# A change to a kernel

A Trainium2 kernel in Tile for eight cores. Each change is traced through the code before it is run; then its result is given, and at the end why.

## The reference

~~~python
import numpy as np
import jax
import jax.numpy as jnp
def _softmax(x, axis=-1):
    return jax.nn.softmax(x, axis=axis)
def _gelu(x):
    return jax.nn.gelu(x, approximate=True)
def _silu(x):
    return jax.nn.silu(x)
def _sigmoid(x):
    return jax.nn.sigmoid(x)
def _layernorm(x, axis=-1, eps=1e-05):
    m = jnp.mean(x, axis=axis, keepdims=True)
    v = jnp.var(x, axis=axis, keepdims=True)
    return (x - m) / jnp.sqrt(v + eps)
def _scatter_add(tgt, idx, src, axis=0):
    return tgt.at[idx].add(src)
def _segment_sum(src, seg, n):
    return jax.ops.segment_sum(src, seg, n)
kernel_name = 'mk_seq_postln_d1_jaxref_r8_ef3ef9'
def setup_float32(seed: int=0):
    np.random.seed(seed)
    _w = jnp.asarray
    def _L0_attn_setup():
        import jax, jax.numpy as jnp
        import numpy as np
        HIDDEN = 512
        NHQ = 32
        NHKV = 8
        HEAD_DIM = HIDDEN // NHQ
        THETA = 10000.0
        def _rope(x, theta_base):
            b, h, s, d = x.shape
            inv_freq = 1.0 / theta_base ** (jnp.arange(0, d, 2, dtype=jnp.float32)[:d // 2] / d)
            freqs = jnp.arange(s, dtype=jnp.float32)[:, None] * inv_freq[None, :]
            cos = jnp.cos(freqs).astype(x.dtype)
            sin = jnp.sin(freqs).astype(x.dtype)
            x1, x2 = (x[..., :d // 2], x[..., d // 2:])
            return jnp.concatenate([x1 * cos - x2 * sin, x2 * cos + x1 * sin], axis=-1)
        key = jax.random.key(0)
        ks = jax.random.split(key, 5)
        std = 1.0 / np.sqrt(HIDDEN)
        x = jax.random.normal(ks[0], (2, 256, HIDDEN), dtype=jnp.float32)
        Wq = jax.random.normal(ks[1], (HIDDEN, HIDDEN), dtype=jnp.float32) * std
        Wk = jax.random.normal(ks[2], (HIDDEN, NHKV * HEAD_DIM), dtype=jnp.float32) * std
        Wv = jax.random.normal(ks[3], (HIDDEN, NHKV * HEAD_DIM), dtype=jnp.float32) * std
        Wo = jax.random.normal(ks[4], (HIDDEN, HIDDEN), dtype=jnp.float32) * std
        return {'x': x, 'Wq': Wq, 'Wk': Wk, 'Wv': Wv, 'Wo': Wo}
    _L0_attn_in = _L0_attn_setup()
    def _L0_ffn_setup():
        import jax, jax.numpy as jnp
        import numpy as np
        TOP_K = 2
        key = jax.random.key(0)
        k0, k1, k2 = jax.random.split(key, 3)
        B, S, D, H, E = (4, 256, 512, 512, 8)
        sc = 1.0 / np.sqrt(D).astype(np.float32)
        x = jax.random.normal(k0, (B, S, D), dtype=jnp.float32)
        W_gate = jax.random.normal(k1, (D, E), dtype=jnp.float32) * sc
        b_gate = jnp.zeros((E,), dtype=jnp.float32)
        W_e = jax.random.normal(k2, (E, D, H), dtype=jnp.float32) * sc
        b_e = jnp.zeros((E, H), dtype=jnp.float32)
        return {'x': x, 'W_gate': W_gate, 'b_gate': b_gate, 'W_e': W_e, 'b_e': b_e}
    _L0_ffn_in = _L0_ffn_setup()
    _d = {'L0_attn_x': _L0_attn_in['x'], 'L0_attn_Wq': _L0_attn_in['Wq'], 'L0_attn_Wk': _L0_attn_in['Wk'], 'L0_attn_Wv': _L0_attn_in['Wv'], 'L0_attn_Wo': _L0_attn_in['Wo'], 'L0_ffn_W_gate': _L0_ffn_in['W_gate'], 'L0_ffn_b_gate': _L0_ffn_in['b_gate'], 'L0_ffn_W_e': _L0_ffn_in['W_e'], 'L0_ffn_b_e': _L0_ffn_in['b_e']}
    _x0 = _d['L0_attn_x']
    _d['L0_attn_x'] = jax.random.normal(jax.random.fold_in(jax.random.key(0), 1), (2, 1024, 512), dtype=_x0.dtype)
    del _x0
    return _d
def reference_float32(L0_attn_x, L0_attn_Wq, L0_attn_Wk, L0_attn_Wv, L0_attn_Wo, L0_ffn_W_gate, L0_ffn_b_gate, L0_ffn_W_e, L0_ffn_b_e):
    def _L0_attn_ref(x, Wq, Wk, Wv, Wo):
        import jax, jax.numpy as jnp
        import numpy as np
        HIDDEN = 512
        NHQ = 32
        NHKV = 8
        HEAD_DIM = HIDDEN // NHQ
        THETA = 10000.0
        def _rope(x, theta_base):
            b, h, s, d = x.shape
            inv_freq = 1.0 / theta_base ** (jnp.arange(0, d, 2, dtype=jnp.float32)[:d // 2] / d)
            freqs = jnp.arange(s, dtype=jnp.float32)[:, None] * inv_freq[None, :]
            cos = jnp.cos(freqs).astype(x.dtype)
            sin = jnp.sin(freqs).astype(x.dtype)
            x1, x2 = (x[..., :d // 2], x[..., d // 2:])
            return jnp.concatenate([x1 * cos - x2 * sin, x2 * cos + x1 * sin], axis=-1)
        b, s, _ = x.shape
        q_per_kv = NHQ // NHKV
        q = (x @ Wq).reshape(b, s, NHQ, HEAD_DIM).transpose(0, 2, 1, 3)
        k = (x @ Wk).reshape(b, s, NHKV, HEAD_DIM).transpose(0, 2, 1, 3)
        v = (x @ Wv).reshape(b, s, NHKV, HEAD_DIM).transpose(0, 2, 1, 3)
        q = _rope(q, THETA)
        k = _rope(k, THETA)
        qg = q.reshape(b, NHKV, q_per_kv, s, HEAD_DIM)
        scores = jnp.einsum('bkgqd,bkmd->bkgqm', qg, k) / np.sqrt(HEAD_DIM)
        causal = jnp.tril(jnp.ones((s, s), dtype=bool))
        scores = jnp.where(causal, scores, -jnp.inf)
        attn = jax.nn.softmax(scores, axis=-1)
        out = jnp.einsum('bkgqm,bkmd->bkgqd', attn, v)
        out = out.reshape(b, NHQ, s, HEAD_DIM).transpose(0, 2, 1, 3).reshape(b, s, HIDDEN)
        return out @ Wo
    def _L0_ffn_ref(x, W_gate, b_gate, W_e, b_e):
        import jax, jax.numpy as jnp
        import numpy as np
        TOP_K = 2
        logits = x @ W_gate + b_gate
        _, top_idx = jax.lax.top_k(logits, TOP_K)
        y_all = jax.nn.relu(jnp.einsum('bsd,edh->bseh', x, W_e) + b_e)
        y = jnp.take_along_axis(y_all, top_idx[..., None], axis=2)
        return y.mean(axis=2)
    x = L0_attn_x
    x = _layernorm(x + _L0_attn_ref(x, L0_attn_Wq, L0_attn_Wk, L0_attn_Wv, L0_attn_Wo), axis=-1)
    x = _layernorm(x + _L0_ffn_ref(x, L0_ffn_W_gate, L0_ffn_b_gate, L0_ffn_W_e, L0_ffn_b_e), axis=-1)
    return x
_drawn_inputs = setup_float32
def setup_float32(seed=0):
    import zlib
    import numpy as np
    out = dict(_drawn_inputs(seed))
    spreads = {'L0_ffn_b_gate': (0.0, 0.1), 'L0_ffn_b_e': (0.0, 0.1)}
    factors = {}
    for name, (base, spread) in spreads.items():
        noise = np.random.default_rng([zlib.crc32(name.encode()), seed]).standard_normal(out[name].shape)
        drawn = base * np.exp(spread * noise) if base else spread * noise
        out[name] = jnp.asarray(drawn.astype(out[name].dtype))
    for name, factor in factors.items():
        out[name] = (out[name] * factor).astype(out[name].dtype)
    return out
def setup_inputs():
    return {k: jnp.asarray(v).astype(jnp.bfloat16) for k, v in setup_float32(0).items()}
def reference(**inputs):
    out = reference_float32(**{k: v.astype(jnp.float32) for k, v in inputs.items()})
    return jax.tree.map(lambda v: v.astype(jnp.bfloat16), out)
~~~

## The kernel

This version passes the check below.

~~~python
from contextlib import ExitStack
import ml_dtypes
import numpy as np
import concourse.bass as bass
from concourse import mybir
from concourse.libnrt import PhysicalAddress, get_dma_mask_from_physical, logical_to_physical_core_id
BF = mybir.dt.bfloat16
F32 = mybir.dt.float32
F16 = mybir.dt.float16
ALU = mybir.AluOpType
ACTF = mybir.ActivationFunctionType
ENG = mybir.EngineType
AX = mybir.AxisListType
S, D, NH, NKV, HD, E = 1024, 512, 32, 8, 16, 8
P = 128
def input_shard_spec():
    return {"L0_attn_x": ("core_a", None, None)}
def _tables():
    inv = 1.0 / 10000.0 ** (np.arange(0, HD, 2, dtype=np.float32) / HD)
    fr = np.arange(S, dtype=np.float32)[:, None] * inv[None, :]
    cos, sin = np.cos(fr), np.sin(fr)
    cosf = np.concatenate([cos, cos], 1)
    sinf = np.concatenate([-sin, sin], 1)
    c = np.arange(256)
    kt = np.zeros((5, P, 256), np.float32)
    for i in range(5):
        tok = 4 * c + i if i < 4 else 4 * (32 * (c // 128) + c % 32) + c % 128 // 32
        for j in range(4):
            kt[i, 32 * j:32 * j + 16] = cosf[tok].T
            kt[i, 32 * j + 16:32 * j + 32] = sinf[tok].T
    qt = np.zeros((4, P, 2, 32), np.float32)
    for i in range(4):
        t = 4 * (128 * np.arange(2)[None, :] + np.arange(128)[:, None]) + i
        qt[i, :, :, :16] = cosf[t]
        qt[i, :, :, 16:] = sinf[t]
    m, j, r, g = np.ogrid[:64, :2, :4, :32]
    tm = np.stack([np.where(4 * (32 * j + g) + r <= 4 * m + i, 0.0, -1e30).reshape(64, 256) for i in range(4)])
    mk = np.zeros((4, P, 32), np.float32)
    for i in range(4):
        for r in range(4):
            for g in range(32):
                mk[i, 32 * r + g] = (4 * g + r <= 4 * np.arange(32) + i)
    return kt, qt.reshape(4, P, 64), mk, tm
def kernel(tc, ins, outs):
    nc = tc.nc
    x, out = ins["L0_attn_x"], outs[0]
    Wq, Wk, Wv, Wo = (ins["L0_attn_" + n] for n in ("Wq", "Wk", "Wv", "Wo"))
    Wg, bg, We, be = (ins["L0_ffn_" + n] for n in ("W_gate", "b_gate", "W_e", "b_e"))
    kt_np, qt_np, mk_np, tm_np = _tables()
    bfnp = ml_dtypes.bfloat16
    ktab_d = nc.inline_tensor(kt_np.astype(np.float16), name="ktab")
    qtab_d = nc.inline_tensor(qt_np.astype(np.float32), name="qtab")
    mask_d = nc.inline_tensor(mk_np.astype(bfnp), name="cmask")
    tmask_d = nc.inline_tensor(tm_np.astype(bfnp), name="tmaskd")
    nbe_d = nc.dram_tensor("nbe_dram", [E, D], BF)
    pid = nc.partition_id()
    ii = pid & 3
    b4 = pid & 4
    with ExitStack() as st:
        cst = st.enter_context(tc.sbuf_pool(name="cst", bufs=1))
        wk2 = st.enter_context(tc.sbuf_pool(name="wk2", bufs=2))
        ppool = st.enter_context(tc.sbuf_pool(name="pp", bufs=6))
        rpool = st.enter_context(tc.sbuf_pool(name="rp", bufs=6))
        psO = st.enter_context(tc.psum_pool(name="psO", bufs=1))
        psM = st.enter_context(tc.psum_pool(name="psM", bufs=3))
        st_ps = st.enter_context(ExitStack())
        pz = {"s": st_ps.enter_context(tc.psum_pool(name="psS", bufs=2))}
        idf = cst.tile([P, P + 64], BF, name="ident_sb")
        ident = idf[:, 0:P]
        fold = idf[:, P:P + 64]
        x_sb = cst.tile([64, 4, D], BF, name="x_sb")
        Wk_sb = cst.tile([P, 4, 128], BF, name="Wk_sb")
        Wv_sb = cst.tile([P, 4, 128], BF, name="Wv_sb")
        Wq_sb = cst.tile([P, 4, D], BF, name="Wq_sb")
        ktab = cst.tile([P, 2, 256], F16, name="ktab_sb")
        qtab = cst.tile([P, 2, 32], F32, name="qtab_sb")
        mask = cst.tile([P, 32], BF, name="mask_sb")
        xo = cst.tile([P, 2, D], BF, name="xo")
        ones = cst.tile([P, P], BF, name="ones")
        Wo_sb = cst.tile([P, 4, D], BF, name="Wo_sb")
        Wg_sb = cst.tile([P, 4, E], BF, name="Wg_sb")
        We_sb = cst.tile([P, E, 4, D], BF, name="We_sb")
        bgb = cst.tile([P, E], BF, name="bgb")
        bE = cst.tile([E, D], BF, name="bE")
        nbE = cst.tile([E, D], BF, name="nbE")
        nb2 = cst.tile([P, 4, D], BF, name="nb2")
        warm = cst.tile([P, 512], BF, name="warm")
        scr = cst.tile([P, 1], F32, name="scr")
        mhalf = cst.tile([P, 1], F32, name="mhalf")
        half = cst.tile([P, 1], F32, name="half")
        epsc = cst.tile([P, 1], F32, name="epsc")
        nc.vector.memset(warm[:], 0.0)
        nc.vector.memset(mhalf[:], -0.5)
        xon = x.rearrange("o (t p r) d -> t p (o r) d", t=2, p=P, r=4)
        Wqv = Wq.rearrange("(p k) n -> p k n", p=P)
        def load(eng, *which):
            for w in which:
                eng.dma_start(out=dmas[w][0], in_=dmas[w][1])
        dmas = dict(
            x=(x_sb[:].rearrange("p r d -> p (r d)"), x.rearrange("o (p r) d -> p (o r) d", r=4)[0:64]),
            Wk=(Wk_sb[:], Wk.rearrange("(p k) n -> p k n", p=P)),
            xo0=(xo[:, 0:1], xon[0][:, bass.ds(ii, 1), :]), xo1=(xo[:, 1:2], xon[1][:, bass.ds(ii, 1), :]),
            Wq0=(Wq_sb[:, :, 0:256], Wqv[:, :, 0:256]), Wq1=(Wq_sb[:, :, 256:512], Wqv[:, :, 256:512]),
            qtab=(qtab[:].rearrange("p t n -> p (t n)"), qtab_d[bass.ds(ii, 1), :, :].rearrange("o p n -> (o p) n")),
            kt0=(ktab[:, 1], ktab_d[4]), kto=(ktab[:, 0:1], ktab_d[bass.ds(ii, 1), :, :].rearrange("o p n -> p o n")),
            Wv=(Wv_sb[:], Wv.rearrange("(p k) n -> p k n", p=P)), Wo=(Wo_sb[:], Wo.rearrange("(p k) n -> p k n", p=P)),
            mask=(mask[:], mask_d[bass.ds(ii, 1), :, :].rearrange("o p n -> (o p) n")),
            Wg=(Wg_sb[:], Wg.rearrange("(p k) n -> p k n", p=P)), be=(bE[:], be[:, :]),
            bg=(bgb[:], bg.rearrange("(o e) -> o e", o=1).to_broadcast([P, E])))
        for e in range(E):
            dmas[f"We{e}"] = (We_sb[:, e], We[e].rearrange("(p k) n -> p k n", p=P))
        def warmup(n, wps=None):
            if wps is None:
                wps = psM.tile([P, 512], F32, name="wps", tag="m")[:]
            for i in range(n):
                nc.tensor.matmul(wps, lhsT=warm[:, 0:P], rhs=warm[:, 0:wps.free_size()], start=True, stop=True)
        Vaug = cst.tile([P, 8, 8, 32], BF, name="Vaug")
        WkE = cst.tile([P, 4, 8, 2, HD], BF, name="WkE")
        xT = cst.tile([P, 4, 2, P], BF, name="xT")
        xq = [cst.tile([P, 4, P], BF, name=f"xq{t}") for t in range(2)]
        KT0 = cst.tile([P, 2, 2, P], BF, name="KT0")
        kvm = [cst.tile([P, 3, 64 + 64 * i], BF, name=f"kvm{i}") for i in range(2)]
        kve = [cst.tile([P, 8, 3, 64 + 64 * i], BF, name=f"kve{i}") for i in range(2)]
        sel = [cst.tile([P, 3, 2 + 2 * i, P], BF, name=f"sel{i}") for i in range(2)]
        QT = [cst.tile([P, 2, 4, P], BF, name=f"QT{t}") for t in range(2)]
        WoC = cst.tile([P, 4, D], BF, name="WoC")
        mxd = cst.tile([P, 4, 64], BF, name="mxd")
        O_tok = [cst.tile([64, D], BF, name=f"O_tok{s}") for s in range(4)]
        wmean = cst.tile([P, 4], F32, name="wmean")
        pinv = cst.tile([P, 1], BF, name="pinv")
        ninv = cst.tile([P, 1], BF, name="ninv")
        xhl = cst.tile([P, 4], F32, name="xhl")
        wtree = cst.tile([P, 4, 512], F32, name="wtree")
        land = [cst.tile([64, 8, 2 if i == 0 else 1, D], BF, name=f"land{i}") for i in range(3)]
        groups = [list(range(8))]
        mine = cst.tile([1, 1], F32, name="mine")
        every = cst.tile([1, 8, 1], F32, name="every")
        good = cst.tile([1, 1], mybir.dt.int32, name="good")
        rcpA = cst.tile([64, 8, 16], F32, name="rcpA")
        nmask = cst.tile([P, 32], F32, name="nmask")
        tmask = cst.tile([64, 256], BF, name="tmask")
        shared = [l[:] for l in land]
        st_cc = st.enter_context(ExitStack())
        cc = st_cc.enter_context(tc.collective(replica_groups=groups, shared_outs=shared + [every[:]] + [k[:] for k in kve], sems=6))
        def key_rows(j, hf, hs):
            if j < 2:
                return KT0[hs, hf, j]
            return sel[0][hs, hf, j - 2] if j < 4 else sel[1][hs, hf, j - 4]
        def x_tr(r, act):
            ps = psM.tile([P, 4, 2, 64], BF, name="xps", tag="m")
            for k in range(4):
                for u in range(2):
                    nc.tensor.transpose(ps[:, k, u], x_sb[:, r + u, k::4], ident[0:64, 0:64])
            o = xT[:].rearrange("p k b (r g) -> p k r b g", r=4)
            eng = nc.scalar.copy if act else nc.vector.tensor_copy
            for u in range(2):
                eng(out=o[:, :, r + u], in_=ps[:, :, u].rearrange("p k (b g) -> p k b g", b=2))
        def xq_tr(t, act):
            ps = psM.tile([P, 4, P], BF, name="xqps", tag="m")
            for k in range(4):
                nc.tensor.transpose(ps[:, k], xo[:, t, k::4], ident)
            (nc.scalar.copy if act else nc.vector.tensor_copy)(out=xq[t][:], in_=ps[:])
        qps, qds = {}, {}
        def q_proj(t, f):
            qps[t, f] = psM.tile([P, 256], F32, name="qp", tag="m")
            for k in range(4):
                nc.tensor.matmul(qps[t, f][:], lhsT=xq[t][:, k], rhs=Wq_sb[:, k, 256 * f:256 * f + 256], start=k == 0, stop=k == 3)
        def q_rope(t, f):
            qa = wk2.tile([P, 16, HD], F32, name="qa")
            qb = wk2.tile([P, 16, HD], F32, name="qb")
            qd = qds[t, f] = wk2.tile([P, 4, 4, 2, HD], BF, name="qd")
            qpv = qps[t, f][:].rearrange("p (h d) -> p h d", h=16)
            cosb = qtab[:, t, 0:16].unsqueeze(1).to_broadcast([P, 16, HD])
            s0 = qtab[:, t, 16:24].unsqueeze(1).to_broadcast([P, 16, 8])
            s1 = qtab[:, t, 24:32].unsqueeze(1).to_broadcast([P, 16, 8])
            nc.vector.tensor_tensor(out=qa[:], in0=qpv, in1=cosb, op=ALU.mult)
            nc.vector.tensor_tensor(out=qb[:, :, 0:8], in0=qpv[:, :, 8:16], in1=s0, op=ALU.mult)
            nc.vector.tensor_tensor(out=qb[:, :, 8:16], in0=qpv[:, :, 0:8], in1=s1, op=ALU.mult)
            nc.vector.tensor_tensor(out=qd[:, :, :, 0, :].rearrange("p q j d -> p j q d"),
                                    in0=qa[:].rearrange("p (j q) d -> p j q d", j=4),
                                    in1=qb[:].rearrange("p (j q) d -> p j q d", j=4), op=ALU.add)
            qdf = qd[:].rearrange("p q j c d -> p (q j) c d")
            nc.vector.tensor_copy(out=qdf[:, :, 1, :], in_=qdf[:, :, 0, :])
        def q_tr(t, f, act):
            qtp = psM.tile([P, 4, P], BF, name="qtp", tag="m")
            qdv = qds[t, f][:].rearrange("p q j c d -> p q (j c d)")
            for q in range(4):
                nc.tensor.transpose(qtp[:, q], qdv[:, q], ident)
            (nc.scalar.copy if act else nc.vector.tensor_copy)(out=QT[t][:, f], in_=qtp[:])
        def k_proj(hf):
            kp = psM.tile([P, 256], F32, name="kp", tag="m")
            for k in range(4):
                nc.tensor.matmul(kp[:], lhsT=WkE[:, k, 4 * hf:4 * hf + 4].rearrange("p g c d -> p (g c d)"),
                                 rhs=xT[:, k].rearrange("p b q -> p (b q)"), start=k == 0, stop=k == 3)
            nc.vector.tensor_tensor(out=KT0[:, hf].rearrange("p b q -> p (b q)"), in0=kp[:], in1=ktab[:, 1], op=ALU.mult)
        def v_proj(act):
            vp = psM.tile([P, 2, 128], F32, name="vp", tag="m")
            for jb in range(2):
                for k in range(4):
                    nc.tensor.matmul(vp[:, jb], lhsT=xT[:, k, jb], rhs=Wv_sb[:, k], start=k == 0, stop=k == 3)
            (nc.scalar.copy if act else nc.vector.tensor_copy)(out=Vaug[:, 0:2, :, 0:16].rearrange("p j g d -> p (j g) d"),
                                                               in_=vp[:].rearrange("p j (g d) -> p (j g) d", g=8))
        def kv_own(t):
            n = 64 + 64 * t
            kp = psM.tile([P, 3, n], F32, name="kvp", tag="m")
            for c in range(3):
                for k in range(4):
                    w = WkE[:, k, 4 * c:4 * c + 4].rearrange("p g c d -> p (g c d)") if c < 2 else Wv_sb[:, k]
                    nc.tensor.matmul(kp[:, c], lhsT=w, rhs=xq[t][:, k, P - n:P], start=k == 0, stop=k == 3)
            tab = ktab[:, 0, 64 + 64 * t:128 + 128 * t].unsqueeze(1).to_broadcast([P, 2, n])
            nc.vector.tensor_tensor(out=kvm[t][:, 0:2], in0=kp[:, 0:2], in1=tab, op=ALU.mult)
            nc.scalar.copy(out=kvm[t][:, 2], in_=kp[:, 2])
            cc.remote_dma_broadcast_einops(kve[t][:], kvm[t][:], remote_sem=cc.sems[4 + t], repeat="R p c f -> S p R c f")
        def kv_take(t):
            cc.wait_inc(cc.sems[4 + t], 16, acquire=[kve[t][:]])
            src = kve[t][:, bass.ds(b4, 4)].rearrange("p r c (b g) -> p (c b) r g", g=32)
            nc.vector.tensor_copy(out=sel[t][:].rearrange("p c b (r g) -> p (c b) r g", r=4), in_=src)
        def v_tr(t, act):
            n = 2 + 2 * t
            ps = psM.tile([P, n, P], BF, name="vtp", tag="m")
            for b in range(n):
                nc.tensor.transpose(ps[:, b], sel[t][:, 2, b], ident)
            (nc.scalar.copy if act else nc.vector.tensor_copy)(out=Vaug[:, n:2 * n, :, 0:16].rearrange("p j g d -> p (j g) d"),
                                                               in_=ps[:].rearrange("p j (g d) -> p (j g) d", g=8))
        wsrc = [Wo_sb[:]]
        def wo_mean(part):
            for i in range(1) if part == 0 else range(1, 9):
                n = 256 >> i
                nxt = wtree[:, :, 512 - 2 * n:512 - n]
                nc.gpsimd.tensor_tensor(out=nxt, in0=wsrc[0][:, :, 0:n], in1=wsrc[0][:, :, n:2 * n], op=ALU.add)
                wsrc[0] = nxt
            if part:
                nc.gpsimd.tensor_scalar(out=wmean[:], in0=wsrc[0].rearrange("p k o -> p (k o)"), scalar1=1.0 / D, scalar2=None, op0=ALU.mult)
        def wo_center(k):
            nc.gpsimd.tensor_tensor(out=WoC[:, k:k + 2], in0=Wo_sb[:, k:k + 2], in1=wmean[:, k:k + 2].unsqueeze(2).to_broadcast([P, 2, D]), op=ALU.subtract)
        def x_mean():
            mp = psM.tile([P, 4], F32, name="mp", tag="m")
            for s in range(4):
                for h in range(2):
                    for k in range(4):
                        nc.tensor.matmul(mp[64 * h:64 * h + 64, s:s + 1], lhsT=xq[s // 2][:, k, 64 * (s % 2):64 * (s % 2) + 64], rhs=ninv[:],
                                         start=k == 0, stop=k == 3)
            hi = wk2.tile([P, 4], BF, name="xhi")
            nc.vector.tensor_copy(out=hi[:], in_=mp[:])
            nc.vector.tensor_copy(out=xhl[0:64], in_=hi[0:64])
            nc.vector.tensor_tensor(out=xhl[64:128], in0=mp[64:128], in1=hi[64:128], op=ALU.subtract)
            nc.gpsimd.tensor_tensor(out=mxd[:], in0=fold.unsqueeze(1).to_broadcast([P, 4, 64]),
                                    in1=xhl[:].unsqueeze(2).to_broadcast([P, 4, 64]), op=ALU.mult)
        pts, OTt = {}, {}
        def diag_mask(eng, pt):
            pm = pt[:, :, :, 0:128].rearrange("p u q (b n) -> p (u q) b n", b=2)[:, :, :, 0:32]
            eng.tensor_tensor(out=pm, in0=pm, in1=mask[:].unsqueeze(1).unsqueeze(1).to_broadcast([P, 8, 2, 32]), op=ALU.mult)
        def scores(g, on_dve=False):
            s, hf, pr = g
            t, h = divmod(s, 2)
            q0 = 64 * h
            dgl = pr == s
            nB = 32 if dgl else 64
            w = 64 + nB
            sps = []
            for jp in range(2):
                sp = pz["s"].tile([P, 2, 512], F32, name="sp", tag="s")
                spv = sp[:, :, 0:4 * w].rearrange("p u (q n) -> p u q n", q=4)
                sps.append(spv)
                for b in range(2):
                    j = 2 * pr + b
                    o0, n = (0, 64) if b == 0 else (64, nB)
                    for u in range(2):
                        jj = 2 * jp + u
                        nc.tensor.matmul(spv[:, u, :, o0:o0 + n], lhsT=key_rows(j, hf, slice(32 * jj, 32 * jj + 32)),
                                         rhs=QT[t][32 * jj:32 * jj + 32, hf, :, q0 + 64 - n:q0 + 64], start=True, stop=True)
            pts[g] = []
            for jp in range(2):
                pt = ppool.tile([P, 2, 4, 128], BF, name="pt")
                nc.scalar.activation(out=pt[:, :, :, 0:w], in_=sps[jp], func=ACTF.Exp, scale=0.25)
                if dgl and not on_dve and jp == 0:
                    diag_mask(nc.gpsimd, pt)
                pts[g].append(pt)
        def pv(g):
            s, hf, pr = g
            nB = 32 if pr == s else 64
            if hf == 0 and pr == 0:
                OTt[s] = psO.tile([P, 2, 4, 64], F32, name="OTs")
            OT = OTt[s][:, hf]
            for b in range(2):
                j = 2 * pr + b
                o0, n = (0, 64) if b == 0 else (64, nB)
                for jj in range(4):
                    nc.tensor.matmul(OT[32 * jj:32 * jj + 32, :, 64 - n:64], lhsT=Vaug[:, j, 4 * hf + jj, :],
                                     rhs=pts[g][jj // 2][:, jj % 2, :, o0:o0 + n], start=j == 0, stop=j == 2 * s + 1)
        def o_fin(s, hf, act):
            ots = wk2.tile([P, 4, 64], BF, name="ots")
            (nc.scalar.copy if act else nc.vector.tensor_copy)(out=ots[:], in_=OTt[s][:, hf])
            def rest():
                otp = psM.tile([64, 4, 4, 32], BF, name="otp", tag="m")
                for q in range(4):
                    nc.tensor.transpose(otp[:, q].rearrange("p j c -> p (j c)"), ots[:, q], ident)
                rcp = rcpA[:, 2 * s + hf].rearrange("p (q j o) -> p q j o", q=4, o=1)
                nc.vector.reciprocal(out=rcp, in_=otp[:, :, :, 16:17])
                ov = O_tok[s][:].rearrange("p (f j q d) -> p f q j d", f=2, j=4, q=4)
                nc.vector.tensor_tensor(out=ov[:, hf], in0=otp[:, :, :, 0:16], in1=rcp.to_broadcast([64, 4, 4, 16]), op=ALU.mult)
            return rest
        def ffn(blk, tail):
            segs = (blk,)
            W = 64
            nz = E // 2
            outs_ = [slice(0, 64), slice(64, P)]
            y2 = land[0][:, 0, blk] if blk < 2 else land[blk - 1][:, 0, 0]
            v = {}
            def a():
                o2 = psM.tile([P, 4, W], BF, name="o2", tag="m")
                for i, s in enumerate(segs):
                    for k in range(4):
                        nc.tensor.transpose(o2[:, k, 64 * i:64 * i + 64], O_tok[s][:, k::4], ident[0:64, 0:64])
                v["OTn"] = wk2.tile([P, 4, W], BF, name="OTn")
                (nc.scalar.copy if tail else nc.vector.tensor_copy)(out=v["OTn"][:], in_=o2[:])
                v["sT"] = psM.tile([P, 4, W], F32, name="sT", tag="m")
            def wS():
                warmup(2, v["sT"][:].rearrange("p k w -> p (k w)"))
            def b():
                sT = v["sT"]
                for i, s in enumerate(segs):
                    cs = slice(64 * i, 64 * i + 64)
                    own = slice(64 * (s % 2), 64 * (s % 2) + 64)
                    nc.tensor.matmul(sT[:, :, cs], lhsT=ones[:], rhs=mxd[:, s].unsqueeze(1).to_broadcast([P, 4, 64]), start=i == 0, stop=False)
                    for k in range(4):
                        nc.tensor.matmul(sT[:, k, cs], lhsT=xo[own, s // 2, k::4], rhs=ident[own, own], start=False, stop=False)
                for k in range(4):
                    for c in range(4):
                        nc.tensor.matmul(sT[:, k], lhsT=WoC[:, c, k::4], rhs=v["OTn"][:, c], start=False, stop=k == 3 and c == 3)
                xh = v["xh"] = wk2.tile([P, 2, 4, W], BF, name="xh")
                nc.vector.tensor_copy(out=xh[:, 0], in_=sT[:])
                v["sq"] = wk2.tile([P, 4, W], BF, name="sq")
                if tail:
                    nc.scalar.activation(out=v["sq"][:], in_=xh[:, 0], func=ACTF.Square)
                else:
                    nc.gpsimd.tensor_tensor(out=v["sq"][:], in0=xh[:, 0], in1=xh[:, 0], op=ALU.mult)
                nc.vector.tensor_tensor(out=xh[:, 1], in0=sT[:], in1=xh[:, 0], op=ALU.subtract)
            def gate():
                lp = v["lp"] = psM.tile([P, E + 1], F32, name="lp", tag="m")
                for k in range(4):
                    for hs in outs_:
                        nc.tensor.matmul(lp[hs, E:E + 1], lhsT=v["sq"][:, k], rhs=pinv[:], start=k == 0, stop=False)
                for a_ in range(2):
                    for k in range(4):
                        for hs in outs_:
                            nc.tensor.matmul(lp[hs, 0:E], lhsT=v["xh"][:, a_, k], rhs=Wg_sb[:, k], start=False, stop=a_ == 1 and k == 3)
                sd = v["sd"] = wk2.tile([P, 1], F32, name="sd")
                if tail:
                    nc.scalar.activation(out=sd[:], in_=lp[:, E:E + 1], func=ACTF.Sqrt, bias=epsc[:])
                else:
                    ve = wk2.tile([P, 1], F32, name="ve")
                    nc.vector.tensor_scalar(out=ve[:], in0=lp[:, E:E + 1], scalar1=1e-5, scalar2=None, op0=ALU.add)
                    nc.gpsimd.tensor_tensor(out=sd[:], in0=ve[:], in1=half[:], op=ALU.pow)
            def lg():
                lg = v["lg"] = wk2.tile([P, E], F32, name="lg")
                nc.vector.scalar_tensor_tensor(out=lg[:], in0=bgb[:], scalar=v["sd"][:], in1=v["lp"][:, 0:E], op0=ALU.mult, op1=ALU.add)
            def top2():
                lg = v["lg"]
                m8 = wk2.tile([P, 8], F32, name="m8")
                nc.vector.max(out=m8[:], in_=lg[:])
                nc.vector.memset(m8[:, 2:8], 3.0e38)
                lr = wk2.tile([P, E], F32, name="lr")
                nc.vector.match_replace(out=lr[:], in_to_replace=m8[:], in_values=lg[:], imm_value=-3.0e38)
                w = wk2.tile([P, E], F32, name="w")
                nc.vector.tensor_tensor(out=w[:], in0=lg[:], in1=lr[:], op=ALU.not_equal)
                v["wb"] = wk2.tile([W, E], BF, name="wb")
                nc.vector.tensor_scalar(out=v["wb"][:], in0=w[0:W], scalar1=v["sd"][0:W], scalar2=0.5, op0=ALU.mult, op1=ALU.mult)
                dg = v["dg"] = wk2.tile([P, nz, W], BF, name="dg")
                for h, hs in enumerate(outs_):
                    nc.gpsimd.tensor_tensor(out=dg[hs], in0=hfold[hs].unsqueeze(1).to_broadcast([64, 4, 64]),
                                            in1=w[hs, h::2].unsqueeze(2).to_broadcast([64, 4, 64]), op=ALU.mult)
            def z(p):
                if tail:
                    zp = pz["z"].tile([P, D], F32, name="zz", tag="z")[:]
                else:
                    zp = psM.tile([P, D], F32, name="zp", tag="m")
                for k in range(4):
                    for h, hs in enumerate(outs_):
                        nc.tensor.matmul(zp[hs], lhsT=v["xh"][:, 0, k], rhs=We_sb[:, len(outs_) * p + h, k], start=k == 0, stop=k == 3)
                v["z", p] = zp if tail else zp[:]
            def r(p):
                v["r", p] = rpool.tile([P, D], BF, name="r")
                nc.vector.scalar_tensor_tensor(out=v["r", p][:], in0=nb2[:, p], scalar=v["sd"][:], in1=v["z", p],
                                               op0=ALU.mult, op1=ALU.max)
            def y(p):
                nc.tensor.matmul(v["yp"][:], lhsT=v["dg"][:, p], rhs=v["r", p][:], start=False, stop=p == nz - 1)
            def wbias():
                wtp = psM.tile([E, W], BF, name="wtp", tag="m")
                nc.tensor.transpose(wtp[:], v["wb"][:], ident[0:W, 0:W])
                wT = v["wT"] = wk2.tile([E, W], BF, name="wT")
                nc.vector.tensor_copy(out=wT[:], in_=wtp[:])
            def y0():
                yp = v["yp"] = psM.tile([W, D], F32, name="yp", tag="m")
                nc.tensor.matmul(yp[:], lhsT=v["wT"][:], rhs=bE[:], start=True, stop=False)
                for k in range(4):
                    nc.tensor.matmul(yp[:, k::4], lhsT=v["xh"][:, 0, k], rhs=ident, start=False, stop=False)
            def fin():
                yp = v["yp"]
                bs = wk2.tile([W, 6], F32, name="bs")
                mv = v["mv"] = wk2.tile([W, 2], F32, name="mv")
                v2 = wk2.tile([W, 1], F32, name="v2")
                rs = v["rs"] = wk2.tile([W, 1], F32, name="rs")
                if tail:
                    nc.vector.bn_stats(out=bs[:], in_=yp[:])
                    nc.vector.bn_aggr(out=mv[:], in_=bs[:])
                    nc.scalar.activation(out=v2[:], in_=mv[:, 1:2], func=ACTF.Sqrt, bias=v["e2"][0:W])
                    nc.vector.reciprocal(out=rs[:], in_=v2[:])
                else:
                    ysb = v["yp"] = wk2.tile([W, D], F32, name="ysb")
                    nc.scalar.copy(out=ysb[:], in_=yp[:])
            def fin1():
                mv = v["mv"]
                bs = wk2.tile([W, 6], F32, name="bs")
                nc.vector.bn_stats(out=bs[:], in_=v["yp"][:])
                nc.vector.bn_aggr(out=mv[:], in_=bs[:])
                e2()
                v2 = wk2.tile([W, 1], F32, name="v2")
                nc.vector.tensor_tensor(out=v2[:], in0=mv[:, 1:2], in1=v["e2"][0:W], op=ALU.add)
                nc.gpsimd.tensor_tensor(out=v["rs"][:], in0=v2[:], in1=mhalf[0:W], op=ALU.pow)
            def e2():
                v["e2"] = wk2.tile([P, 1], F32, name="e2")
                nc.vector.scalar_tensor_tensor(out=v["e2"][:], in0=v["sd"][:], scalar=1e-5, in1=v["sd"][:], op0=ALU.mult, op1=ALU.mult)
            def fin2():
                nc.vector.tensor_scalar(out=y2, in0=v["yp"][:], scalar1=v["mv"][:, 0:1], scalar2=v["rs"][:], op0=ALU.subtract, op1=ALU.mult)
            L = lambda f, *a_: (lambda: f(*a_))
            d = dict(e2=e2, lg=lg, wS=wS, a=a, b=b, gate=gate, top2=top2, wbias=wbias, y0=y0, fin=fin, fin1=fin1, fin2=fin2)
            for p in range(nz):
                d.update({f"z{p}": L(z, p), f"r{p}": L(r, p), f"c{p}": L(y, p)})
            return d
        ov = out.rearrange("b (c i) d -> b c i d", i=4)
        def send(k, cc, last):
            for arm in tc.SwitchCoreId([ENG.Pool, ENG.SP] + ([ENG.Activation] if last else []), n=128):
                rank = arm.logical % 8
                phys = [logical_to_physical_core_id(arm.logical - rank + r, arm.node_id_4) for r in range(8)]
                inc = sum(bin(get_dma_mask_from_physical(phys[r], phys[0])).count("1") for r in range(1, 8))
                if rank == 0:
                    cc.wait_entry_barrier(synchronizes=[land[k][:]])
                    cc.wait_inc(cc.sems[k], inc, acquire=[land[k][:]])
                    for b in range(2):
                        for u in range(land[k].shape[2]):
                            c0 = 64 * (k + 1) if k else 64 * u
                            (nc.scalar if last and b else nc.sync).dma_start(out=ov[b, c0:c0 + 64], in_=land[k][:, 4 * b:4 * b + 4, u])
                else:
                    dst = PhysicalAddress.from_phys(logical_to_physical_core_id(arm.logical - rank, arm.node_id_4))
                    cc.remote_dma(land[k][:, rank], land[k][:, 0], remote_sem=cc.sems[k], pid=dst.pnc, routing_id=dst.rid,
                                  dma_engine_mask=get_dma_mask_from_physical(arm.pa.phys, dst.phys))
        def flag():
            cl = wk2.tile([64, 8, 16], F32, name="cl")
            okb = wk2.tile([64, 8, 16], BF, name="okb")
            nc.vector.tensor_scalar(out=cl[:], in0=rcpA[:], scalar1=1e-30, scalar2=1e25, op0=ALU.max, op1=ALU.min)
            nc.vector.tensor_tensor(out=okb[:], in0=cl[:], in1=rcpA[:], op=ALU.is_equal)
            fps = psO.tile([1, 128], F32, name="OTs")
            nc.tensor.matmul(fps[:], lhsT=ones[0:64, 0:1], rhs=okb[:].rearrange("p a b -> p (a b)"), start=True, stop=True)
            nc.vector.tensor_reduce(out=mine[:], in_=fps[:], op=ALU.add, axis=AX.X)
            cc.remote_dma_broadcast_einops(every[:], mine[:], remote_sem=cc.sems[3], repeat="R p f -> S p R f")
        def spread():
            cc.wait_inc(cc.sems[3], 16, acquire=[every[:]])
            tot = wk2.tile([1, 1], F32, name="tot")
            nc.vector.tensor_reduce(out=tot[:], in_=every[:].rearrange("p a b -> p (a b)"), op=ALU.add, axis=AX.X)
            nc.vector.tensor_copy(out=good[:], in_=tot[:])
        def row_max(s, hf):
            t, h = divmod(s, 2)
            mx = wk2.tile([64, 4, 4, 1], F32, name="mx")
            for q in range(4):
                for jj in range(4):
                    hs = slice(32 * jj, 32 * jj + 32)
                    sp = pz["s"].tile([64, 2, 512], F32, name="sp", tag="s")
                    nk = 2 * s + 2
                    for j in range(nk):
                        nc.tensor.matmul(sp[:, j // 4, 128 * (j % 4):128 * (j % 4) + 128], lhsT=QT[t][hs, hf, q, 64 * h:64 * h + 64],
                                         rhs=key_rows(j, hf, hs), start=True, stop=True)
                    spf = sp[:].rearrange("p a b -> p (a b)")
                    nc.vector.tensor_tensor(out=spf[:, 256 * s:256 * s + 256], in0=spf[:, 256 * s:256 * s + 256], in1=tmask[:], op=ALU.add)
                    nc.vector.tensor_reduce(out=mx[:, q, jj], in_=spf[:, 0:256 * s + 256], op=ALU.max, axis=AX.X)
            mt = wk2.tile([64, 4, 4, 32], BF, name="mt")
            nc.vector.memset(mt[:], 0.0)
            nc.vector.tensor_scalar(out=mx[:], in0=mx[:], scalar1=-1.0, scalar2=None, op0=ALU.mult)
            for c in range(3):
                nc.vector.tensor_copy(out=mt[:, :, :, c:c + 1], in_=mx[:])
                if c < 2:
                    nc.vector.tensor_tensor(out=mx[:], in0=mx[:], in1=mt[:, :, :, c:c + 1], op=ALU.subtract)
            mp = psM.tile([P, 4, 64], BF, name="mrp", tag="m")
            for q in range(4):
                nc.tensor.transpose(mp[:, q], mt[:, q].rearrange("p j c -> p (j c)"), ident[0:64, 0:64])
            mrows = wk2.tile([P, 4, 64], BF, name="mrows")
            nc.vector.tensor_copy(out=mrows[:], in_=mp[:])
            return mrows
        def safe_scores(g, mrows):
            s, hf, pr = g
            t, h = divmod(s, 2)
            q0 = 64 * h
            dgl = pr == s
            nB = 32 if dgl else 64
            pts[g] = []
            for jp in range(2):
                sp = pz["s"].tile([P, 2, 512], F32, name="sp", tag="s")
                spv = sp[:].rearrange("p u (q n) -> p u q n", q=4)
                for u in range(2):
                    hs = slice(64 * jp + 32 * u, 64 * jp + 32 * u + 32)
                    for b in range(2):
                        o0, n = (0, 64) if b == 0 else (64, nB)
                        nc.tensor.matmul(spv[:, u, :, o0:o0 + n], lhsT=key_rows(2 * pr + b, hf, hs), rhs=QT[t][hs, hf, :, q0 + 64 - n:q0 + 64],
                                         start=b == 0, stop=False)
                        nc.tensor.matmul(spv[:, u, :, o0:o0 + n], lhsT=ones[hs], rhs=mrows[hs, :, 64 - n:64], start=False, stop=b == 1)
                    if dgl:
                        for b in range(2):
                            pm = spv[:, u, :, 64 * b:64 * b + 32]
                            nc.vector.tensor_tensor(out=pm, in0=pm, in1=nmask[:].unsqueeze(1).to_broadcast([P, 4, 32]), op=ALU.add)
                pt = ppool.tile([P, 2, 4, 128], BF, name="pt")
                for b in range(2):
                    cs = slice(64 * b, 64 * b + (64 if b == 0 else nB))
                    nc.scalar.activation(out=pt[:, :, :, cs], in_=spv[:, :, :, cs], func=ACTF.Exp, scale=0.25)
                pts[g].append(pt)
        def safe():
            nc.sync.dma_start(out=tmask[:], in_=tmask_d[bass.ds(ii, 1), :, :].rearrange("o p n -> (o p) n"))
            nc.vector.tensor_scalar(out=nmask[:], in0=mask[:], scalar1=1.0, scalar2=1e30, op0=ALU.subtract, op1=ALU.mult)
            with tc.psum_pool(name="psS2", bufs=2) as pz["s"], tc.collective(replica_groups=groups, shared_outs=shared, sems=3) as c2:
                for s in range(4):
                    for hf in range(2):
                        mrows = row_max(s, hf)
                        for pr in range(s + 1):
                            safe_scores((s, hf, pr), mrows)
                            pv((s, hf, pr))
                        o_fin(s, hf, True)()
                for k in range(4):
                    p = ffn(k, False)
                    for n in "a wS b gate lg top2 wbias y0 z0 r0 c0 z1 r1 c1 z2 r2 c2 z3 r3 c3 fin fin1 fin2".split():
                        p[n]()
                    if k:
                        send(k - 1, c2, False)
        def guard():
            v = nc.values_load(good[0:1, 0:1], min_val=0, max_val=65536)
            with tc.If(v != 65536):
                safe()
        hfold = cst.tile([P, 64], BF, name="hfold")
        grp = [(s, hf, pr) for s in range(4) for hf in range(2) for pr in range(s + 1)]
        F = [ffn(k, k == 3) for k in range(4)]
        plan = {}
        def pro(slot, *items):
            plan.setdefault(slot, []).extend([lambda f=f, a=a: f(*a) for f, *a in items])
        def ff(slot, k, names):
            plan.setdefault(slot, []).extend([F[k][n] for n in names.split()])
        pro("0a", (v_proj, True), (q_proj, 1, 0), (wo_center, 0), (wo_center, 2))
        pro("0b", (q_rope, 1, 0))
        pro("1x", (kv_take, 0))
        pro("1a", (v_tr, 0, False), (q_proj, 1, 1), (warmup, 1))
        pro("2a", (x_mean,), (q_rope, 1, 1), (q_tr, 1, 0, False), (warmup, 2))
        ff("2a", 0, "a")
        pro("3a", (q_tr, 1, 1, False), (warmup, 1))
        pro("4x", (kv_take, 1))
        for slot, k, names in (
                ("3a", 0, "b"), ("4a", 0, "z0 gate"), ("4b", 0, "lg r0 top2"), ("5a", 0, "z1 r1"),
                ("6a", 0, "wbias z2 r2"), ("6a", 1, "a"), ("7a", 0, "z3 r3"), ("8a", 1, "b"), ("9a", 0, "y0 c0 c1 c2 c3 fin"), ("9b", 0, "fin1"),
                ("10a", 1, "z0 gate"), ("10b", 1, "lg r0 top2"), ("11a", 1, "z1 r1"), ("11b", 0, "fin2"),
                ("12a", 1, "wbias z2 r2"), ("12a", 2, "a"), ("13a", 1, "z3 r3"), ("13a", 2, "b"), ("14a", 1, "y0 c0 c1 c2 c3 fin"), ("14b", 1, "fin1"),
                ("15a", 2, "z0 gate"), ("15b", 2, "lg r0 top2"), ("16a", 2, "z1 r1"), ("16b", 1, "fin2"),
                ("17a", 2, "wbias"), ("18a", 2, "z2")):
            ff(slot, k, names)
        pro("5a", (v_tr, 1, False))
        with tc.manual_schedule(engines={ENG.PE, ENG.Activation, ENG.DVE, ENG.Pool, ENG.SP}):
            load(nc.scalar, "x", "Wq0", "Wk")
            load(nc.sync, "xo0", "qtab", "kt0", "kto", "xo1", "Wq1", "be", "mask")
            nc.gpsimd.memset(ident, 1.0)
            nc.gpsimd.affine_select(out=ident, in_=ident, pattern=[[1, P]], compare_op=ALU.is_equal, fill=0.0, base=0, channel_multiplier=-1)
            for h in range(2):
                hs = slice(64 * h, 64 * h + 64)
                nc.gpsimd.tensor_copy(out=fold[hs], in_=ident[hs, hs])
            nc.scalar.activation(out=scr[:], in_=mhalf[:], func=ACTF.Exp)
            load(nc.scalar, "Wv")
            nc.gpsimd.memset(Vaug[:, :, :, 16:32], 1.0)
            nc.gpsimd.memset(ones[:], 1.0)
            nc.gpsimd.memset(half[:], 0.5)
            nc.gpsimd.memset(epsc[:], 1e-5)
            nc.gpsimd.memset(ninv[:], -1.0 / D)
            nc.gpsimd.memset(pinv[:], 1.0 / D)
            warmup(6)
            nc.gpsimd.tensor_scalar(out=hfold[:], in0=fold, scalar1=0.5, scalar2=None, op0=ALU.mult)
            wkv = Wk_sb[:].rearrange("p k (g d) -> p (k g) d", g=8)
            we_ = WkE[:].rearrange("p k g c d -> p (k g) c d")
            nc.gpsimd.tensor_copy(out=we_[:, :, 0, :], in_=wkv)
            nc.vector.tensor_copy(out=we_[:, :, 1, 0:8], in_=wkv[:, :, 8:16])
            nc.vector.tensor_copy(out=we_[:, :, 1, 8:16], in_=wkv[:, :, 0:8])
            load(nc.sync, "Wo")
            x_tr(0, False)
            x_tr(2, True)
            xq_tr(0, False)
            warmup(2)
            q_proj(0, 0)
            q_rope(0, 0)
            k_proj(0)
            kv_own(0)
            xq_tr(1, True)
            q_proj(0, 1)
            q_tr(0, 0, True)
            scores(grp[0], True)
            wo_mean(0)
            q_rope(0, 1)
            k_proj(1)
            kv_own(1)
            q_tr(0, 1, False)
            wo_mean(1)
            load(nc.sync, "Wg", "bg")
            nc.vector.tensor_scalar(out=nbE[:], in0=bE[:], scalar1=-1.0, scalar2=None, op0=ALU.mult)
            nc.sync.dma_start(out=nbe_d[:, :], in_=nbE[:])
            load(nc.sync, "We0", "We1")
            nbv = nbe_d[:, :].rearrange("(q h) n -> h q n", h=2)
            for h in range(2):
                nc.sync.dma_start(out=nb2[64 * h:64 * h + 64], in_=nbv[h:h + 1].to_broadcast([64, 4, D]))
            load(nc.sync, *[f"We{e}" for e in range(2, E)])
            rest = []
            on_dve = (0, 1, 5, 11, 15, 19)
            for i, g in enumerate(grp[:-1]):
                s, hf, pr = g
                scores(grp[i + 1], i + 1 in on_dve)
                if pr == s:
                    if i in on_dve:
                        diag_mask(nc.vector, pts[g][0])
                    diag_mask(nc.vector, pts[g][1])
                for f in plan.get(f"{i}x", []) + rest + plan.get(f"{i}a", []):
                    f()
                pv(g)
                rest = [o_fin(s, hf, True)] if pr == s else []
                for f in plan.get(f"{i}b", []):
                    f()
        def run(k, names):
            for n in names.split():
                F[k][n]()
        with tc.manual_schedule(engines={ENG.PE, ENG.Activation, ENG.DVE}):
            diag_mask(nc.vector, pts[grp[-1]][0])
            diag_mask(nc.vector, pts[grp[-1]][1])
            send(0, cc, False)
            st_ps.close()
            pz["z"] = st_ps.enter_context(tc.psum_pool(name="psZ", bufs=4, reuse_waits="tile"))
            run(2, "r2 z3")
            pv(grp[-1])
            run(2, "r3")
            rest = o_fin(3, 1, True)
            nc.scalar.activation(out=scr[:], in_=epsc[:], func=ACTF.Sqrt)
            run(2, "y0 c0")
            rest()
            run(2, "c1 c2 c3")
            run(3, "a")
            flag()
            run(2, "fin")
            run(3, "wS b")
            run(2, "fin1")
            run(3, "z0 gate z1 z2 lg r0 top2")
            run(3, "wbias r1 r2 z3 y0 c0 c1 e2 r3 c2 c3")
            run(2, "fin2")
            send(1, cc, False)
            run(3, "fin fin2")
            send(2, cc, True)
            spread()
            st_ps.close()
            st_cc.close()
        guard()
~~~

## The check

Each version is built for the chip and then run in the instruction-level simulator with its race detector on. The run must end, and the outputs must be finite and agree with the reference within bounds. A version can fail by a data race, a semaphore race, a deadlock, NaN or inf, wrong values, a read of memory that it has not written, or a refusal by the build. The simulator fills memory that was never written with NaN and refuses most reads of bytes that still belong to an earlier tile. Tile gives a tile its slot at its first write; tiles of one tag take their slots in the order in which the code first writes them, while other ready work may be reordered; a deadlock over slots is found when the kernel is built.

## Change 1, to the kernel above

~~~diff
--- before.py
+++ after.py
@@ -48,9 +48,9 @@
     Wg, bg, We, be = (ins["L0_ffn_" + n] for n in ("W_gate", "b_gate", "W_e", "b_e"))
     kt_np, qt_np, mk_np, tm_np = _tables()
     bfnp = ml_dtypes.bfloat16
-    ktab_d = nc.inline_tensor(kt_np.astype(np.float16), name="ktab")
-    qtab_d = nc.inline_tensor(qt_np.astype(np.float32), name="qtab")
-    mask_d = nc.inline_tensor(mk_np.astype(bfnp), name="cmask")
+    tab_d = nc.inline_tensor(np.concatenate([
+        kt_np[:4].astype(np.float16).view(np.uint16), np.broadcast_to(kt_np[4:].astype(np.float16).view(np.uint16), (4, P, 256)),
+        mk_np.astype(bfnp).view(np.uint16), qt_np.astype(np.float32).view(np.uint16)], 2), name="tables")
     tmask_d = nc.inline_tensor(tm_np.astype(bfnp), name="tmaskd")
     nbe_d = nc.dram_tensor("nbe_dram", [E, D], BF)
     pid = nc.partition_id()
@@ -72,9 +72,10 @@
         Wk_sb = cst.tile([P, 4, 128], BF, name="Wk_sb")
         Wv_sb = cst.tile([P, 4, 128], BF, name="Wv_sb")
         Wq_sb = cst.tile([P, 4, D], BF, name="Wq_sb")
-        ktab = cst.tile([P, 2, 256], F16, name="ktab_sb")
-        qtab = cst.tile([P, 2, 32], F32, name="qtab_sb")
-        mask = cst.tile([P, 32], BF, name="mask_sb")
+        tab = cst.tile([P, 672], mybir.dt.uint16, name="tab_sb")
+        ktab = tab[:, 0:512].bitcast(F16).rearrange("p (t n) -> p t n", t=2)
+        mask = tab[:, 512:544].bitcast(BF)
+        qtab = tab[:, 544:672].bitcast(F32).rearrange("p (t n) -> p t n", t=2)
         xo = cst.tile([P, 2, D], BF, name="xo")
         ones = cst.tile([P, P], BF, name="ones")
         Wo_sb = cst.tile([P, 4, D], BF, name="Wo_sb")
@@ -101,10 +102,8 @@
             Wk=(Wk_sb[:], Wk.rearrange("(p k) n -> p k n", p=P)),
             xo0=(xo[:, 0:1], xon[0][:, bass.ds(ii, 1), :]), xo1=(xo[:, 1:2], xon[1][:, bass.ds(ii, 1), :]),
             Wq0=(Wq_sb[:, :, 0:256], Wqv[:, :, 0:256]), Wq1=(Wq_sb[:, :, 256:512], Wqv[:, :, 256:512]),
-            qtab=(qtab[:].rearrange("p t n -> p (t n)"), qtab_d[bass.ds(ii, 1), :, :].rearrange("o p n -> (o p) n")),
-            kt0=(ktab[:, 1], ktab_d[4]), kto=(ktab[:, 0:1], ktab_d[bass.ds(ii, 1), :, :].rearrange("o p n -> p o n")),
+            tab=(tab[:], tab_d[bass.ds(ii, 1), :, :].rearrange("o p n -> (o p) n")),
             Wv=(Wv_sb[:], Wv.rearrange("(p k) n -> p k n", p=P)), Wo=(Wo_sb[:], Wo.rearrange("(p k) n -> p k n", p=P)),
-            mask=(mask[:], mask_d[bass.ds(ii, 1), :, :].rearrange("o p n -> (o p) n")),
             Wg=(Wg_sb[:], Wg.rearrange("(p k) n -> p k n", p=P)), be=(bE[:], be[:, :]),
             bg=(bgb[:], bg.rearrange("(o e) -> o e", o=1).to_broadcast([P, E])))
         for e in range(E):
@@ -249,7 +248,7 @@
         pts, OTt = {}, {}
         def diag_mask(eng, pt):
             pm = pt[:, :, :, 0:128].rearrange("p u q (b n) -> p (u q) b n", b=2)[:, :, :, 0:32]
-            eng.tensor_tensor(out=pm, in0=pm, in1=mask[:].unsqueeze(1).unsqueeze(1).to_broadcast([P, 8, 2, 32]), op=ALU.mult)
+            eng.tensor_tensor(out=pm, in0=pm, in1=mask.unsqueeze(1).unsqueeze(1).to_broadcast([P, 8, 2, 32]), op=ALU.mult)
         def scores(g, on_dve=False):
             s, hf, pr = g
             t, h = divmod(s, 2)
@@ -506,7 +505,7 @@
                     if dgl:
                         for b in range(2):
                             pm = spv[:, u, :, 64 * b:64 * b + 32]
-                            nc.vector.tensor_tensor(out=pm, in0=pm, in1=nmask[:].unsqueeze(1).to_broadcast([P, 4, 32]), op=ALU.add)
+                            nc.vector.tensor_tensor(out=pm, in0=pm, in1=nmask.unsqueeze(1).to_broadcast([P, 4, 32]), op=ALU.add)
                 pt = ppool.tile([P, 2, 4, 128], BF, name="pt")
                 for b in range(2):
                     cs = slice(64 * b, 64 * b + (64 if b == 0 else nB))
@@ -514,7 +513,7 @@
                 pts[g].append(pt)
         def safe():
             nc.sync.dma_start(out=tmask[:], in_=tmask_d[bass.ds(ii, 1), :, :].rearrange("o p n -> (o p) n"))
-            nc.vector.tensor_scalar(out=nmask[:], in0=mask[:], scalar1=1.0, scalar2=1e30, op0=ALU.subtract, op1=ALU.mult)
+            nc.vector.tensor_scalar(out=nmask[:], in0=mask, scalar1=1.0, scalar2=1e30, op0=ALU.subtract, op1=ALU.mult)
             with tc.psum_pool(name="psS2", bufs=2) as pz["s"], tc.collective(replica_groups=groups, shared_outs=shared, sems=3) as c2:
                 for s in range(4):
                     for hf in range(2):
@@ -560,14 +559,13 @@
         pro("5a", (v_tr, 1, False))
         with tc.manual_schedule(engines={ENG.PE, ENG.Activation, ENG.DVE, ENG.Pool, ENG.SP}):
             load(nc.scalar, "x", "Wq0", "Wk")
-            load(nc.sync, "xo0", "qtab", "kt0", "kto", "xo1", "Wq1", "be", "mask")
+            load(nc.sync, "xo0", "tab", "Wv", "xo1", "Wq1")
             nc.gpsimd.memset(ident, 1.0)
             nc.gpsimd.affine_select(out=ident, in_=ident, pattern=[[1, P]], compare_op=ALU.is_equal, fill=0.0, base=0, channel_multiplier=-1)
             for h in range(2):
                 hs = slice(64 * h, 64 * h + 64)
                 nc.gpsimd.tensor_copy(out=fold[hs], in_=ident[hs, hs])
             nc.scalar.activation(out=scr[:], in_=mhalf[:], func=ACTF.Exp)
-            load(nc.scalar, "Wv")
             nc.gpsimd.memset(Vaug[:, :, :, 16:32], 1.0)
             nc.gpsimd.memset(ones[:], 1.0)
             nc.gpsimd.memset(half[:], 0.5)
@@ -600,7 +598,7 @@
             kv_own(1)
             q_tr(0, 1, False)
             wo_mean(1)
-            load(nc.sync, "Wg", "bg")
+            load(nc.sync, "be", "Wg", "bg")
             nc.vector.tensor_scalar(out=nbE[:], in0=bE[:], scalar1=-1.0, scalar2=None, op0=ALU.mult)
             nc.sync.dma_start(out=nbe_d[:, :], in_=nbE[:])
             load(nc.sync, "We0", "We1")
~~~

### Trace

1. The diff, hunk by hunk.
- Hunk 1: three inline tensors become one uint16 tensor `tab_d`, concatenated on axis 2.
- Hunk 2: SBUF tiles `ktab`, `qtab`, `mask` become views of one tile `tab` of `[P, 672]` uint16.
- Hunk 3: DMA entries `qtab`, `kt0`, `kto`, `mask` become `tab`, indexed by `ii`.
- Hunk 4: `diag_mask` reads `mask.unsqueeze(1)` without `[:]`.
- Hunk 5: `safe_scores` reads `nmask.unsqueeze(1)` without `[:]`, though `nmask` is not one of the new views.
- Hunk 6: `safe` reads `in0=mask`.
- Hunk 7: the SP loads become `"xo0", "tab", "Wv", "xo1", "Wq1"`, and the Activation load of `"Wv"` goes.
- Hunk 8: `"be"` moves to just before `"Wg", "bg"`.
- No PSUM bank, `tag=` or semaphore argument changes.

2. Do the DRAM pieces have matching shapes? `kt_np` is `(5, 128, 256)`. `kt_np[:4].astype(np.float16).view(np.uint16)` is `(4, 128, 256)`. `kt_np[4:]` is `(1, 128, 256)` and is broadcast to `(4, P, 256)`. `mk_np` is `(4, 128, 32)`, and bf16 viewed as uint16 keeps 32. `qt_np` is returned as `qt.reshape(4, P, 64)` in fp32; viewed as uint16, its contiguous last axis doubles to 128. The sum is 256 + 256 + 32 + 128 = 672, the tile's width. Axes 0 and 1 are 4 and 128 in every piece.

3. Does each view name the right columns? Columns 0:512 as F16 with `t=2` give `[P, 2, 256]`: t=0 holds columns 0..255, core row `ii` of the key table, and t=1 holds columns 256..511, table 4. The old loads put `ktab_d[4]` into `ktab[:, 1]` and row `ii` into `ktab[:, 0:1]`, so the halves agree. Columns 512:544 hold the mask, 32 bf16 values. Columns 544:672 are 128 uint16, hence 64 fp32, rearranged to `[P, 2, 32]`. The old DMA wrote the same `p (t n)` order. For `ii` = 0 the row is 0 and for `ii` = 3 it is 3; the four-row tensor covers `pid & 3`.

4. Alignment of the bitcasts. The fp32 view starts at column 544, byte 1088, which divides by 4; the row is 1344 bytes, also a multiple of 4, so the partition step is 336 fp32 elements. The mask starts at byte 1024. The Trainium skill's SBUF page requires an operand to start at a multiple of its element size, and each view does. Views taken before the first write are no new idea here: `fold = idf[:, P:P + 64]` is one as well, and the address belongs to the tile either way.

5. Does the load write everything that is read? `tab=(tab[:], tab_d[bass.ds(ii, 1), :, :].rearrange("o p n -> (o p) n"))` moves `[128, 672]` uint16 to uint16, with no cast, so an SP-issued DMA is allowed. The skill's DMA page makes casting a GpSimd-only feature; here the reinterpretation is in the views, outside the DMA. All 672 columns are written once, and no later instruction writes `tab`.

6. Are the readers ordered behind that DMA? `q_rope` reads `qtab[:, t, 0:16]`, `k_proj` reads `ktab[:, 1]`, `kv_own` reads `ktab[:, 0, 64:128]` for t=0 and `ktab[:, 0, 128:256]` for t=1, and `diag_mask` reads `mask`. All four come after `load(nc.sync, "xo0", "tab", ...)` in the code and are views of the one tile written. Their dependence on the write is tracked through that tile, with the semaphores generated. Having several dtypes over one tile leaves the byte ranges unchanged. This closes as a race question.

7. Operand legality. `q_rope` multiplies PSUM fp32 `qpv` by an SBUF fp32 broadcast: one PSUM input. `k_proj` takes PSUM `kp` and F16 SBUF. `diag_mask` on Pool takes two bf16 SBUF inputs, no PSUM. All start at partition 0, so no quadrant differs. `ktab[:, 0, 64 + 64 * t:128 + 128 * t]` on the `[P, 2, 256]` view has width 64 for t=0 and 128 for t=1, equal to n.

8. Moved `Wv`. Readers are `kv_own` (`Wv_sb[:, k]`) and `v_proj` at slot 0a. The SP load now precedes both in the code, before `kv_own(0)`. The removed Activation load carried no hand-written wait. The SP loads in front of it wait on nothing computed, so the new position adds no cycle.

9. Moved `be`. The first reader is `nc.vector.tensor_scalar(out=nbE[:], in0=bE[:], ...)`, right after `load(nc.sync, "be", "Wg", "bg")`. SP issues `be` before `nc.sync.dma_start(out=nbe_d[:, :], in_=nbE[:])`, which waits for DVE, and DVE waits for `be`. The chain is `be`, DVE, store, with no edge back. What precedes `be` on SP is `load(nc.sync, "Wo")` and the earlier loads. `kv_own` issues broadcasts whose issuing queue is not printed; its inputs `xq`, `WkE`, `Wv_sb` and `ktab` do not need `be` in any case. The later reader `y0` uses `bE` far behind.

10. Names left over. Is `"mask"`, `"qtab"`, `"kt0"` or `"kto"` still passed to `load`? The one call that had them is rewritten, and the remaining calls use `Wo`, `Wg`, `bg`, `be`, `We0`..`We7`, `x`, `Wq0`, `Wk`. `ktab_d`, `qtab_d` and `mask_d` have no reader left. The name `tab` inside `kv_own` is a local assigned before use there, so it hides the tile only in that function; `dmas` captured the tile earlier.

11. `nmask.unsqueeze(1)`. `nmask = cst.tile([P, 32], F32, name="nmask")` is a tile, not a slice. `safe` sits under `tc.If(v != 65536)`, which is a runtime branch, so its body is traced at every build; `row_max` and `safe_scores` do run at trace time. With dgl true (s=0, pr=0) the line is reached at once. Does a tile itself offer `unsqueeze`? The printed code slices every other tile before reshaping it. If the method exists on tiles, `[P, 32]` becomes `[P, 1, 32]`, broadcast to `[P, 4, 32]`, the same operand as before. If it does not, the build stops there. No printed line decides it.

12. Values of `nmask` itself: `in0=mask` gives (mask − 1)·1e30, the same as before.

13. Space: ktab 1024 + qtab 256 + mask 64 = 1344 bytes per partition, and `tab` is 1344; nothing grows.

14. Weighing. Packing, offsets, ordering and queue positions close by shapes and by the single write of `tab`. The riskiest new access in data is the fp32 view at byte 1088, closed by its offset and the 672-wide row. The remaining exposure is the bare tile in `nmask.unsqueeze(1)`, which would be a build refusal if a tile lacks the method; a tile that takes AP-style indexing and has `shape` plausibly takes AP methods too. The forecast is a pass, with a build refusal as the main alternative.

Verdict before the run: it passes the check (chance of passing: 64 in 100).

### Result

The version passed the check.

## Why change 1 passed

A near version produced NaN or inf:

~~~text
concourse.bass_interp.WorkerFailure: Worker process crashed during simulation: 1 (exit code 1), 2 (exit code 1), 3 (exit code 1), 4 (exit code 1), 5 (exit code 1), 6 (exit code 1), 7 (exit code 1), 8 (exit code 1)
Worker 1 raised bass_rust.NonfiniteError: tables has 316 nan elements, 0.3673735119047619%
(The other workers' errors are in this exception's `raised`, and on stderr.)
~~~

From that version to this one:

~~~diff
--- before.py
+++ after.py
@@ -51,5 +51,5 @@
     tab_d = nc.inline_tensor(np.concatenate([
         kt_np[:4].astype(np.float16).view(np.uint16), np.broadcast_to(kt_np[4:].astype(np.float16).view(np.uint16), (4, P, 256)),
-        mk_np.astype(bfnp).view(np.uint16), qt_np.astype(np.float32).view(np.uint16)], 2).view(np.float16), name="tables")
+        mk_np.astype(bfnp).view(np.uint16), qt_np.astype(np.float32).view(np.uint16)], 2), name="tables")
     tmask_d = nc.inline_tensor(tm_np.astype(bfnp), name="tmaskd")
     nbe_d = nc.dram_tensor("nbe_dram", [E, D], BF)
@@ -73,6 +73,6 @@
         Wv_sb = cst.tile([P, 4, 128], BF, name="Wv_sb")
         Wq_sb = cst.tile([P, 4, D], BF, name="Wq_sb")
-        tab = cst.tile([P, 672], F16, name="tab_sb")
-        ktab = tab[:, 0:512].rearrange("p (t n) -> p t n", t=2)
+        tab = cst.tile([P, 672], mybir.dt.uint16, name="tab_sb")
+        ktab = tab[:, 0:512].bitcast(F16).rearrange("p (t n) -> p t n", t=2)
         mask = tab[:, 512:544].bitcast(BF)
         qtab = tab[:, 544:672].bitcast(F32).rearrange("p (t n) -> p t n", t=2)
~~~

Packing three formats into one tensor is most fragile in the dtype under which the mixed bytes travel. Here `tab_d` is built from `.view(np.uint16)` pieces and `tab` is `mybir.dt.uint16`, so the load `tab=(tab[:], tab_d[bass.ds(ii, 1), :, :]...)` moves integers, and only the readers see F16, BF or F32 through `bitcast`.

The near version differed only there: it ended the array with `.view(np.float16)`, made `tab` F16 and so needed no bitcast for `ktab`. Its message says `tables has 316 nan elements, 0.3673735119047619%`. 316 over that share is 86016 = 128 × 672, one `ii` slice, so the checker judged the slice the load reads as fp16. The likely culprits are low halves of the fp32 `qt_np` words: the bf16 mask holds only 0 and 1 (0x3F80, a finite fp16), and the high half of a sine or cosine does not have fp16's all-ones exponent. The bytes were the same; the finite-value rule comes from the message.

The rest holds by layout: 256 + 256 + 32 + 128 = 672 columns, the mask at byte 1024, `qtab` at byte 1088, a multiple of 4 as the Trainium skill's SBUF page requires. `be` is still issued before `nbE` reads `bE`.

On a chip. No chip run of this version is shown, and a pass in the simulator leaves that open.

The trace in hindsight. The forecast was right. Steps 2 to 5 decided it: widths, view columns, alignment and one uncast uint16 load.

Step 5 notes `no cast` and puts the reinterpretation in the views, but does not ask what the same bytes would look like to a finite-value check under a float dtype. Step 14 ranks the fp32 view at byte 1088 as riskiest, yet the near run broke on the carrier's dtype.

Step 11 left open whether a bare tile has `unsqueeze` and rested the forecast on a guess; the pass settles that the build accepts `nmask.unsqueeze(1)`. Step 9 left the queue of the broadcasts open but did not rest on it, since their inputs do not need `be`. The values that `safe` computes are not run as far as the printed result shows.

To carry over. When tables of different formats are packed into one tensor, check that the DRAM tensor and the tile that carry them have an integer dtype, since this simulator rejects a load whose bytes read as NaN in the declared float dtype.
